# A change to a kernel

A Trainium2 kernel in raw Bass. Each change is traced through the code before it is run; then its result is given, and at the end why.

## The inputs

The reference program's inputs, by name, type and shape:

~~~text
x: float32 [6250, 512]
src: int32 [100000]
dst: int32 [100000]
L0_gnn_t_emb: float32 [256]
L0_gnn_W: float32 [512, 512]
L0_gnn_b: float32 [512]
L0_gnn_Wt: float32 [256, 512]
L0_gnn_bt: float32 [512]
L1_gnn_Wl1: float32 [512, 512]
L1_gnn_Wr1: float32 [512, 512]
L1_gnn_b1: float32 [512]
L1_gnn_Wl2: float32 [512, 512]
L1_gnn_Wr2: float32 [512, 512]
L1_gnn_b2: float32 [512]
~~~

## The kernel

This version passes the check below. Parts that the changes do not touch are left out, as marked.

~~~python
import concourse.bass as bass
from concourse import mybir
from contextlib import ExitStack
def gnn_resnorm(nc, x, src, dst, t_emb, w0, b0, wt, bt, wl1t, wr1t, b1, wl2t, wr2t, b2, out):
    fp32, f32r, bf16 = mybir.dt.float32, mybir.dt.float32r, mybir.dt.bfloat16
    i32, i16 = mybir.dt.int32, mybir.dt.int16
    ALU, ACT = mybir.AluOpType, mybir.ActivationFunctionType
    N, D = x.shape
    E = src.shape[0]
    P = 128
    T = -(-N // P)
    TAIL = N - (T - 1) * P
    KD = D // P
    KE = t_emb.shape[0] // P
    EPS = 1e-5
    TILE_BITS = 63
    assert T + 1 <= TILE_BITS
    CH = 2
    GROUP = CH * P
    SLOTS = 10
    HR = 5
    REAL = -(-E // GROUP)
    NG = REAL + 1
    NBLK = REAL // SLOTS
    TAIL_GROUP = NBLK * SLOTS
    assert REAL == TAIL_GROUP + 1 and NBLK % 2 == 1
    PLANES = 3
    NC = NG * CH
    QC = 7
    CQ = NC // QC
    NW = TAIL_GROUP // HR
    SB = -(-NG // P)
    PR = 2
    SORT_GAP = 6500
    FIN_LAG = 3
    DEV_LAG = FIN_LAG + 1
    NORM_LAG = DEV_LAG + 1
    STORE_LAG = NORM_LAG + 1
    ENDS = T - FIN_LAG - 1
    assert STORE_LAG == FIN_LAG + 3 and ENDS == T - 4
    ROOT_WINDOWS = 0.75 * NW
    ROOTS_DONE = 34
    assert ROOTS_DONE * SLOTS // HR > ROOT_WINDOWS + 2 * SLOTS // HR
    NL = 3
    EC = -(-E // P)
    TWOS = [(t, min(2, T // 7 - t % (T // 7))) for t in range(T) if t % (T // 7) % 2 == 0]
    HB = 34
    EPAD = NG * GROUP
    NB, BT = 7, T // 7
    assert EC % HB == 0 and NB * BT == T and EC // HB % 2 == 1
    assert CQ * QC == NC and CQ <= P and EPAD > P * EC
    ctx = ExitStack()
    with ctx:
        def sb(name, shape, dt, scope=ctx):
            return scope.enter_context(nc.sbuf_tensor(name, shape, dt))
        def pb(name, shape, dt):
            return ctx.enter_context(nc.psum_tensor(name, shape, dt))
        def sem(name):
            return ctx.enter_context(nc.semaphore(name))
        src_rows = nc.dram_tensor("src_rows", [NG, GROUP], i32, kind="Internal").ap()
        dst_rows = nc.dram_tensor("dst_rows", [NG, GROUP], i32, kind="Internal").ap()
        tables = [nc.dram_tensor(f"table{n}", [(T + (n == 0)) * P, PLANES * D], bf16, kind="Internal").ap() for n in range(NL)]
        rows32 = [nc.dram_tensor(f"rows32_{n}", [(T + 2) * P, D], fp32, kind="Internal").ap() for n in range(1, NL)]
        X = sb("X", [P, T, D], fp32)
        idx_tab = sb("idx_tab", [P, (NBLK + 1) * SLOTS * CH], fp32)
        dst_tab = sb("dst_tab", [P, NC], i16)
        dst_end = sb("dst_end", [P, CH], fp32)
        tile_base = sb("tile_base", [P, T + 1], fp32)
        ended = sb("ended", [1, 1 + NG], i32)
        halves = sb("halves", [1, 2 + NW], i32)
        end_at = sb("end_at", [1, T], i32)
        dst_rel = sb("dst_rel", [P, (NBLK + 1) * SLOTS * CH], bf16)
        rooted = sb("rooted", [1, 2 + NW], i32)
        b_all = sb("b_all", [P, D], fp32)
        ones = sb("ones", [P, P], fp32)
# ... lines 76 to 114 left out
        iota_s = sb("iota_s", [P, SB], fp32, mid)
# ... lines 116 to 118 left out
        rooted_w = sb("rooted_w", [P, 2], fp32, mid)
# ... lines 120 to 134 left out
        W = sb("W", [P, 2, KD, D], fp32)
# ... lines 136 to 140 left out
        hbuf = sb("hbuf", [P, D], fp32)
# ... lines 142 to 148 left out
        before = sb("before", [P, P], fp32, sort)
# ... lines 150 to 156 left out
        raw = sb("raw", [P, SLOTS, CH, PLANES * D], bf16)
# ... lines 158 to 174 left out
        S = {n: sem(n) for n in names}
# ... lines 176 to 178 left out
        own_planes = selfbuf[:, :].bitcast(bf16)
        def tile_of_x(t1):
            return X2[:, bass.ds(t1 * D - D, D)]
        def column(per_node, t1):
            return per_node[:, bass.ds(t1 - 1, 1)]
        def product(t1):
            return prod_ps[:, bass.ds((t1 % PR) * D, D)]
        def sums_of(L, t1, cols=D):
            return sum_ps[:, bass.ds(((t1 + T * L) % 2) * D, cols)]
        def drained(L, t1):
            return type(t1) is int and t1 >= ENDS + L
        def plane(L, t1, p, count=1):
            cols = slice(p * D, (p + count) * D)
            return raw[:, T - t1, 0, cols] if drained(L, t1) else planes[:, cols]
        def middles(L, t1):
            return L * (T - ENDS + 1) + t1 - (ENDS + L) + 1
        def remainder(L, t1):
            return raw[:, T - t1, 1, 0:2 * D].bitcast(fp32) if drained(L, t1) else hbuf[:, :]
        def hidden(t1):
            return raw[:, 6 + (T - t1) // 2, (T - t1) % 2, 0:2 * D].bitcast(fp32) if drained(1, t1) else hbuf[:, :]
        def ended_before(which, g, groups):
            return nc.values_load_multi_w_load_instructions(
                ended[0:1, bass.ds(g, groups + 1)], engines=[which], min_val=0, max_val=T,
                skip_runtime_bounds_check_because="a count of the T tiles, made by a sum of T comparisons")[1]
        def halves_before(which, b):
            return nc.values_load_multi_w_load_instructions(
                halves[0:1, bass.ds(b * (SLOTS // HR), SLOTS // HR + 1)], engines=[which], min_val=0, max_val=T,
                skip_runtime_bounds_check_because="a count of the T tiles, made by a sum of T comparisons")[1]
        def last_half(which):
            return nc.values_load_multi_w_load_instructions(
                halves[0:1, NW:NW + 2], engines=[which], min_val=0, max_val=T,
                skip_runtime_bounds_check_because="a count of the T tiles, made by a sum of T comparisons")[1]
        def rooted_before(which, b):
            return nc.values_load_multi_w_load_instructions(
                rooted[0:1, bass.ds(b * (SLOTS // HR), SLOTS // HR + 1)], engines=[which], min_val=0, max_val=T + 1,
                skip_runtime_bounds_check_because="held between 0 and T + 1 when it is made")[1]
        def lagged(t1, lag):
            return nc.s_assert_within(t1 - lag, 1, T, skip_runtime_bounds_check_because="the first tiles are left out")
        def each(eng, first, end, part, most=T):
            with eng.If(end > first):
                with eng.Fori(first & TILE_BITS, end) as t:
                    part(nc.s_assert_within(t + 1, 1, most, skip_runtime_bounds_check_because="a tile of the graph"))
                eng.nop()
        def load_columns(eng, buf, skip):
            for p0, p1 in ((0, P // 16 * 14), (P // 16 * 14, P - 1)):
                eng.dma_start(buf[p0:p1, :], dst[p0 * EC + skip:p1 * EC + skip].rearrange("(p c) -> p c", c=EC)
                              ).then_inc(S["dst_loaded"], 16)
            left = E - (P - 1) * EC - skip
            eng.dma_start(buf[P - 1:P, 0:left], dst[E - left:E].rearrange("(a c) -> a c", a=1)
                          ).then_inc(S["dst_loaded"], 16)
            eng.wait_ge(S["pad_made"], 1)
            eng.dma_start(buf[P - 1:P, left:EC], hpad[0:1, 0:EC - left]).then_inc(S["dst_loaded"], 16)
        @block.sync
        def _(sp):
            load_columns(sp, dst_nat, 0)
            full = E // GROUP * GROUP
            for rows, edges in ((src_rows, src), (dst_rows, dst)):
                flat = rows.rearrange("g e -> (g e)")
                sp.dma_start(flat[0:full].rearrange("(g e) -> g e", e=GROUP),
                             edges[0:full].rearrange("(g e) -> g e", e=GROUP)).then_inc(S["edges_copied"], 16)
                sp.dma_start(flat[full:E].rearrange("(a e) -> a e", a=1),
                             edges[full:E].rearrange("(a e) -> a e", a=1)).then_inc(S["edges_copied"], 16)
                sp.dma_start(flat[E:EPAD].rearrange("(a e) -> a e", a=1),
                             hpad[0:1, 0:EPAD - E]).then_inc(S["edges_copied"], 16)
            sp.wait_ge(S["consts_made"], 1)
            for rows, j in ((rows32[0], 0), (rows32[0], 1), (rows32[1], 0), (rows32[1], 1), (tables[0], 0)):
                to = rows[(T + j) * P:(T + j + 1) * P, :]
                zero = zeros[:, :]
                if rows is not tables[0]:
                    zero = zero.bitcast(fp32)
                width = zero.shape[1]
                sp.dma_start(to.rearrange("p (c e) -> p c e", e=width),
                             zero.unsqueeze(1).to_broadcast([P, to.shape[1] // width, width])
                             ).then_inc(S["zero_stored"], 16)
            sp.wait_ge(S["x_tail_zero"], 1)
            sp.dma_start(X[0:TAIL, T - 1, :], x[(T - 1) * P:N, :]).then_inc(S["x_loaded"], 16)
# ... lines 255 to 259 left out
            with sp.If(sp.value_load(unsorted[0:1, 0:1], min_val=0, max_val=EPAD) > 0):
                for rows, buf in ((src_rows, sort_src), (dst_rows, sort_dst)):
                    flat = rows.rearrange("g e -> (g e)")
                    sp.dma_start(buf[:, :],
# ... lines 264 to 278 left out
            def load_weights(n, w, done):
                sp.dma_start(W[:, n, :, :], w.rearrange("(k p) d -> p k d", p=P)).then_inc(S[done], 16)
            def load_bias(row):
                sp.dma_start(b_all[:, :], row.rearrange("(a d) -> a d", a=1).to_broadcast([P, D])
                             ).then_inc(S["b_loaded"], 16)
# ... lines 284 to 307 left out
                def landed(blk, n):
                    fills = NBLK + 1 if n == 0 else NBLK
                    sp.wait_ge(slot_full[n], blk * (16 * CH) + 16 * CH * (fills * L + 1))
                    sp.sem_inc(S["gathered"], 1)
# ... lines 312 to 322 left out
        def _(pool):
# ... lines 324 to 338 left out
            nc.gpsimd.iota(iota_row[:, :], [[1, P]], base=0, channel_multiplier=0,
                           allow_small_or_imprecise_dtypes=True).then_inc(S["consts_made"], 1)
            pool.wait_ge(S["consts_made"], 1)
            nc.gpsimd.affine_select(out=ident[:, :], in_=ident[:, :], compare_op=ALU.not_equal, fill=1.0, base=0,
                                    pattern=[[-1, P]], channel_multiplier=1).then_inc(S["consts_made"], 1)
            pool.wait_ge(S["hist_done"], 1)
            nc.gpsimd.iota(iota_t[:, :], [[1, T + 1]], base=0, channel_multiplier=0,
                           allow_small_or_imprecise_dtypes=True)
            nc.gpsimd.iota(iota_s[:, :], [[P, SB]], base=0, channel_multiplier=1,
                           allow_small_or_imprecise_dtypes=True).then_inc(S["consts_made"], 1)
            pool.wait_ge(S["order_known"], 1)
            with pool.If(pool.value_load(unsorted[0:1, 0:1], min_val=0, max_val=EPAD) > 0):
                nc.gpsimd.affine_select(out=before[:, :], in_=ones[:, :], compare_op=ALU.is_gt, fill=0.0, base=0,
                                        pattern=[[1, P]], channel_multiplier=-1)
                nc.gpsimd.affine_select(out=not_before[:, :], in_=ones[:, :], compare_op=ALU.is_ge, fill=0.0, base=0,
                                        pattern=[[-1, P]], channel_multiplier=1).then_inc(S["sort_consts"], 1)
                last_edge = pool.to_reg(E - 1)
                with pool.Fori(0, EC) as c:
                    pool.wait_ge(S["sort_placed"], c + 1)
                    for k, rows in enumerate((src_rows, dst_rows)):
                        pool.sem_inc(S["sort_taken"], 1)
                        nc.gpsimd.indirect_dma_start(
                            out=rows.rearrange("g (e a) -> (g e) a", a=1),
                            out_offset=bass.IndirectOffsetOnAxis(ap=place_i[:, 0:1], axis=0),
                            in_=edge_val[:, k:k + 1], in_offset=None,
                            bounds_check=last_edge, oob_is_err=False).then_inc(S["sort_scattered"], 16)
                pool.wait_ge(S["sort_done"], 2)
            pool.nop()
            pool.wait_ge(S["zero_stored"], 16 * 5)
            for L in range(NL):
                if L == 0:
                    pool.wait_ge(S["stage_stored0"], 16 * 4)
                    pool.wait_ge(S["stage_stored1"], 16 * 3)
                else:
                    pool.wait_ge(S["planes_stored"], 16 * (T * L + STORE_LAG + 1))
                def gather(blk, half, groups):
                    pool.wait_ge(S["idx_copied"], blk + ((NBLK + 1) * L + 1))
                    for n in range(groups):
                        pool.wait_ge(S["pe_done"], blk * SLOTS + (REAL * L + n + 1))
                        pool.sem_inc(S["slot_claimed"], 1)
                        for j in range(CH):
                            at = (half * SLOTS + n) * CH + j
                            nc.gpsimd.indirect_dma_start(
                                out=raw[:, n, j, :], out_offset=None, in_=tables[L][:, :],
                                in_offset=bass.IndirectOffsetOnAxis(ap=idx_ring[:, at:at + 1], axis=0),
                            ).then_inc(slot_full[n], 16)
                with pool.Fori(0, NBLK - 1, 2) as blk:
# ... lines 386 to 390 left out
        def _(dve):
            v = nc.vector
            count = [0]
            def link(ins):
                count[0] += 1
                ins.then_inc(S["chain"], 1)
                dve.wait_ge(S["chain"], count[0])
# ... lines 398 to 403 left out
            dve.sem_inc(S["split_step"], 2 * STORE_LAG)
# ... lines 405 to 418 left out
            def one_hots(b, half):
                dve.wait_ge(S["oh_used"], b + 1)
                lo_b = dst_lo[:, bass.ds(b * HB, HB)].unsqueeze(1).to_broadcast([P, P, HB])
                hi_b = dst_hi[:, bass.ds(b * HB, HB)].unsqueeze(1).to_broadcast([P, T, HB])
                v.tensor_tensor(oh_lo[:, half, :, :], iota_lo[:, :, :], lo_b, ALU.is_equal)
                v.tensor_tensor(oh_hi[:, half, :, :], iota_lo[:, 0:T, :], hi_b,
                                ALU.is_equal).then_inc(S["oh_ready"], 1)
# ... lines 426 to 433 left out
            link(v.tensor_scalar(rcnt[:, :], cnt[:, :], 1.0, None, ALU.max))
            v.tensor_scalar(dinv[:, :], cnt[:, :], 1.0, None, ALU.add).then_inc(S["deg_made"], 1)
            link(v.reciprocal(rcnt[:, :], rcnt[:, :]))
            dve.wait_ge(S["deg_made"], 2)
# ... lines 438 to 444 left out
            with dve.If(dve.value_load(unsorted[0:1, 0:1], min_val=0, max_val=EPAD) > 0):
# ... lines 446 to 452 left out
                v.tensor_scalar(sort_skip[:, :], sort_tile[:, :], 0.0, float(2 * EPAD), ALU.is_lt,
                                ALU.mult).then_inc(S["sort_done"], 1)
                dve.wait_ge(S["sort_done"], 1)
                with dve.Fori(0, EC) as c:
# ... lines 457 to 462 left out
                    v.tensor_tensor(sort_at[:, 0, :], aggT_ps[:, 0:T], grp_f[:, 0, :],
                                    ALU.add).then_inc(S["sort_read"], 1)
                    dve.wait_ge(S["sort_read"], c * 3 + 1)
                    v.scalar_tensor_tensor(sort_at[:, 1, :], sort_at[:, 0, :], 1.0, sort_oh[:, :], ALU.mult, ALU.mult,
                                           accum_out=place[:, :]).then_inc(S["sort_read"], 1)
                    dve.wait_ge(S["sort_read"], c * 3 + 2)
                    v.tensor_tensor(place_i[:, :], place[:, :], sort_skip[:, col],
                                    ALU.add).then_inc(S["sort_read"], 1)
                    dve.wait_ge(S["sort_read"], c * 3 + 3)
                    dve.sem_inc(S["sort_placed"], 1)
                    dve.wait_ge(S["sort_counted"], c + 1)
                    dve.wait_ge(S["sort_scattered"], (c + 1) * 32)
                dve.sem_inc(S["sort_done"], 1)
            dve.nop()
            link(v.tensor_copy(grp_i[:, 1, :], grp_f[:, 1, :]))
            link(v.tensor_scalar(grp_s[:, 1, :], grp_i[:, 1, :], 8, None, ALU.arith_shift_right))
            v.tensor_scalar(win_last[:, :], iota_s[:, 0:1], float(HR), float(HR - 1), ALU.mult, ALU.add)
            link(v.tensor_scalar(rooted_w[:, 1:2], iota_s[:, 0:1], -1.0 / ROOT_WINDOWS, 1.0 - 1.0 / ROOT_WINDOWS,
                                 ALU.mult, ALU.add))
            link(v.tensor_scalar(rooted_w[:, 1:2], rooted_w[:, 1:2], 0.0, None, ALU.max))
            link(v.tensor_tensor(rooted_w[:, 1:2], rooted_w[:, 1:2], rooted_w[:, 1:2], ALU.mult))
            link(v.tensor_scalar(rooted_w[:, 1:2], rooted_w[:, 1:2], float(-T), float(T + 1), ALU.mult, ALU.add))
            link(v.tensor_scalar(end_g[:, :], grp_s[:, 1, :], 0.0, float(REAL - 1), ALU.max, ALU.min))
            v.tensor_copy(end_at[0:1, :], end_g[0:1, :])
            for q in range(SB):
                v.tensor_scalar(pick[:, q, :], end_g[:, :], iota_s[:, q:q + 1], 0.0, ALU.is_le,
                                ALU.add, accum_out=ended_s[:, q:q + 1])
            link(v.tensor_scalar(pick[:, SB, :], end_g[:, :], win_last[:, :], 0.0, ALU.is_le, ALU.add,
                                 accum_out=ended_w[:, :]))
            v.tensor_copy(ended_h[:, :], ended_w[:, :])
            link(v.tensor_scalar(rooted_w[:, 0:1], ended_w[:, :], 1.0, rooted_w[:, 1:2], ALU.add, ALU.max))
            v.tensor_scalar(rooted_w[:, 0:1], rooted_w[:, 0:1], float(T + 1), None,
                            ALU.min).then_inc(S["ended_made"], 1)
            dve.wait_ge(S["rows_loaded"], 32)
            v.tensor_copy(drow_f[0:CQ, :, :], drow_nat[0:CQ, :, :])
            v.tensor_scalar(src_f[0:CQ, :, :], src_nat[0:CQ, :, :], 0.0, float(N - 1), ALU.max,
                            ALU.min).then_inc(S["rows_cast"], 1)
            def biases():
                dve.wait_ge(S["bias_ps"], 1)
                dve.wait_ge(S["consts_made"], 2)
                v.tensor_copy(ident_b[:, :], ident[:, :])
                v.tensor_copy(bin_row[0:1, :], selfT_ps[0:1, :]).then_inc(S["b0_made"], 1)
                dve.wait_ge(S["ended_ps"], 1)
                v.tensor_copy(ended[0:1, 1:1 + NG], hist_ps[0:1, 0:NG])
                v.tensor_copy(rooted[0:1, 1:2 + NW], aggT_ps[0:1, 0:1 + NW])
                v.tensor_copy(halves[0:1, 1:2 + NW], aggT_ps[0:1, P:P + 1 + NW])
                v.tensor_copy(ended_f[0:1, :], hist_ps[0:1, 0:SB * P]).then_inc(S["ended_copied"], 1)
            def edge_tables():
                dve.wait_ge(S["src_ps"], 1)
                v.tensor_copy(idx_tab[:, 0:4 * CQ], tmp_ps[0][:, 0:4 * CQ])
                v.tensor_copy(idx_tab[:, 4 * CQ:NC], tmp_ps[1][:, 0:NC - 4 * CQ]).then_inc(S["tabs_made"], 1)
                dve.wait_ge(S["dst_ps"], 1)
                v.tensor_copy(dst_f[:, 0:4 * CQ], tmp_ps[2][:, 0:4 * CQ])
                v.tensor_copy(dst_f[:, 4 * CQ:NC], tmp_ps[3][:, 0:NC - 4 * CQ]).then_inc(S["tabs_made"], 1)
                dve.wait_ge(S["tabs_made"], 2)
                link(v.tensor_copy(iota_ps[:, 0:P], iota_row[:, :]))
            def relative_targets():
                dve.wait_ge(S["tabs_made"], 2)
                dve.wait_ge(S["base_ps"], 1)
                v.tensor_copy(dst_tab[:, :], dst_f[:, :])
                v.tensor_copy(rel_f[:, 0:CH], dst_f[:, 0:CH])
                link(v.scalar_tensor_tensor(
                    rel_f[:, CH:NC].rearrange("p (g j) -> p g j", j=CH),
                    hist_ps[:, 0:NG - 1].unsqueeze(2).to_broadcast([P, NG - 1, CH]), -float(P),
                    dst_f[:, CH:NC].rearrange("p (g j) -> p g j", j=CH), ALU.mult, ALU.add))
                v.tensor_scalar(dst_rel[:, 0:NC], rel_f[:, :], -1.0, float(P), ALU.max,
                                ALU.min).then_inc(S["rel_made"], 1)
                dve.wait_ge(S["rel_made"], 1)
            def low_planes(n):
                first, many = TWOS[n]
                dve.wait_ge(S["middle_made"], n + 1)
                b, k = first // BT, first % BT
                v.tensor_tensor(stage[:, b % 2, k:k + many, 2, :], left_of[:, n % 2, 0:many, :],
                                stage[:, b % 2, k:k + many, 1, :], ALU.subtract).then_inc(S["staged"], 1)
# ... lines 537 to 557 left out
            def own_rows(L, r):
                with dve.If(r > 1):
                    prev = nc.s_assert_within(r - 1, 1, T, skip_runtime_bounds_check_because="round 1 is left out")
                    dve.wait_ge(S["root_ready"], r + (T + 1) * (L - 1))
                    if L == 1:
                        v.tensor_tensor(tile_of_x(prev), root_ps[:, :], b_all[:, :],
                                        ALU.add).then_inc(S["root_added"], 1)
                    else:
                        v.tensor_tensor(tile_of_x(prev), b_all[:, :], tile_of_x(prev),
                                        ALU.add).then_inc(S["b2_added"], 1)
                        dve.wait_ge(S["b2_added"], prev)
                        v.tensor_tensor(tile_of_x(prev), root_ps[:, :], tile_of_x(prev),
                                        ALU.add).then_inc(S["root_added"], 1)
                dve.nop()
            def finish(L, t1):
# ... lines 573 to 577 left out
                if L == 1:
                    v.tensor_tensor(tile_of_x(t1), product(t1), tile_of_x(t1), ALU.add).then_inc(S["prod_read"], 1)
                    return
                v.scalar_tensor_tensor(tile_of_x(t1), product(t1), 1.0, tile_of_x(t1), ALU.mult, ALU.add,
                                       accum_out=column(sums, t1)).then_inc(S["prod_read"], 1)
                dve.wait_ge(S["prod_read"], t1 + (T * L + PR + 1))
                v.tensor_scalar(column(sums, t1), column(sums, t1), -1.0 / D, None,
                                ALU.mult).then_inc(S["mean_ready"], 1)
            def norm(L, t1):
                ends = L // 2 * T
                dve.wait_ge(S["root_taken"], t1 + (ends + NORM_LAG))
                v.reciprocal(column(root, t1), column(root, t1)).then_inc(S["rstd_ready"], 1)
                dve.wait_ge(S["rstd_ready"], t1 + (ends + NORM_LAG))
                v.tensor_scalar(tile_of_x(t1), tile_of_x(t1), column(sums, t1), column(root, t1), ALU.add,
                                ALU.mult).then_inc(S["norm_ready"], 1)
            def split(L, t1):
                rows = tile_of_x(t1) if L == 0 else hidden(t1)
                tile = t1 + (T * L + STORE_LAG)
                dve.wait_ge(S["high_ready"], tile)
                if L == 1:
                    dve.wait_ge(S["h_ready"], t1 + (DEV_LAG + 1))
                    dve.wait_ge(S["h_stored"], t1 * 16 + (DEV_LAG + 1) * 16)
                dve.wait_ge(S["planes_ready"], tile)
                v.tensor_tensor(remainder(L, t1), rows, plane(L, t1, 0), ALU.subtract).then_inc(S["split_step"], 1)
                dve.wait_ge(S["split_step"], tile * 2 - 1)
                v.tensor_copy(plane(L, t1, 1), remainder(L, t1)).then_inc(S["split_step"], 1)
                dve.wait_ge(S["split_step"], tile * 2)
                v.tensor_tensor(plane(L, t1, 2), remainder(L, t1), plane(L, t1, 1),
                                ALU.subtract).then_inc(S["planes_ready"], 1)
            def take_high(L, t1):
                rows = tile_of_x(t1) if L == 0 else hidden(t1)
                dve.wait_ge(S["high_ready"], t1 + (T * L + STORE_LAG))
                if L == 1:
                    dve.wait_ge(S["h_ready"], t1 + (DEV_LAG + 1))
                v.tensor_tensor(remainder(L, t1), rows, plane(L, t1, 0), ALU.subtract).then_inc(S["split_step"], 2)
            def take_middle(L, t1):
                dve.wait_ge(S["mid_ready"], middles(L, t1))
                v.tensor_tensor(plane(L, t1, 2), remainder(L, t1), plane(L, t1, 1),
                                ALU.subtract).then_inc(S["planes_ready"], 1)
            for L in range(NL):
                if L == 2:
                    dve.wait_ge(S["x_reloaded"], 16 * T)
                if L > 0:
                    dve.wait_ge(S["b_loaded"], 16 * L)
                def tile_end(t1):
                    g = dve.value_load(end_at[0:1, bass.ds(t1 - 1, 1)], min_val=0, max_val=REAL - 1)
                    dve.wait_ge(S["next_used"], t1 + T * L)
                    v.tensor_copy(dst_end[:, :], dst_tab[:, bass.ds(g * CH, CH)]).then_inc(S["end_copied"], 1)
                    dve.wait_ge(S["end_copied"], t1 + T * L)
                    for j in range(CH):
# ... lines 628 to 630 left out
                    if L == 0:
                        v.tensor_tensor(tile_of_x(t1), selfT_ps[:, :], tile_of_x(t1),
                                        ALU.add).then_inc(S["x_biased"], 1)
                    with dve.If(t1 > FIN_LAG):
                        finish(L, lagged(t1, FIN_LAG))
# ... lines 636 to 645 left out
                def half_block(which, cols, done):
                    dve.wait_ge(S["pe_done"], done)
                    v.tensor_tensor(
                        oh[:, which * HR:(which + 1) * HR, :, :].rearrange("p n j e -> p (n j) e"),
                        iota_ps[:, 0:P].unsqueeze(1).to_broadcast([P, HR * CH, P]),
                        dst_rel[:, cols].unsqueeze(2).to_broadcast([P, HR * CH, P]),
                        ALU.is_equal).then_inc(S["oh_made"], HR)
                def groups(b):
                    ends = halves_before(mybir.EngineType.DVE, b)
                    if L > 0:
                        rounds = rooted_before(mybir.EngineType.DVE, b)
                    for half in range(2):
                        if L > 0:
                            each(dve, rounds[half], rounds[half + 1], lambda r: own_rows(L, r), T + 1)
                        each(dve, ends[half], ends[half + 1], tile_end)
                        half_block(1 - half, bass.ds(b * (SLOTS * CH) + (half + 1) * HR * CH, HR * CH),
                                   b * SLOTS + (REAL * L + (half + 2) * HR))
# ... lines 663 to 709 left out
        def _(act):
            a = nc.scalar
            act.sem_inc(S["h_stored"], 16 * (DEV_LAG + 1))
            act.sem_inc(S["planes_stored"], 16 * (STORE_LAG + 1))
            act.sem_inc(S["high_ready"], STORE_LAG)
            act.sem_inc(S["aggT_ready"], 1)
            act.sem_inc(S["agg_ready"], 1)
            act.sem_inc(S["h_ready"], DEV_LAG + 1)
# ... lines 718 to 725 left out
            def middle_planes(n):
                first, many = TWOS[n]
                b, k = first // BT, first % BT
                act.wait_ge(S["left_made"], n + 1)
                a.activation(stage[:, b % 2, k:k + many, 1, :], left_of[:, n % 2, 0:many, :],
                             ACT.Copy).then_inc(S["middle_made"], 1)
            for n, (first, many) in enumerate(TWOS):
                b = first // BT
# ... lines 734 to 742 left out
            def next_indices(to_half, of_block):
                a.activation(idx_ring[:, bass.ds(to_half * (SLOTS * CH), SLOTS * CH)],
                             idx_tab[:, bass.ds(of_block * (SLOTS * CH), SLOTS * CH)],
                             ACT.Copy).then_inc(S["idx_copied"], 1)
            for blk in range(2):
                next_indices(blk, blk)
# ... lines 749 to 752 left out
            def take_transposed(L, t1):
                act.wait_ge(S["aggT_done"], t1 + T * L)
                a.activation(aggT[:, :], aggT_ps[:, :], ACT.Copy).then_inc(S["aggT_ready"], 1)
            def tile_end(L, t1):
                scale = (dinv, rcnt, rcnt)[L]
# ... lines 758 to 766 left out
                a.activation(agg[:, :], sums_of(L, t1), ACT.Copy,
                             scale=scale[:, bass.ds(t1 - 1, 1)]).then_inc(S["agg_ready"], 1)
                if L == 0:
                    act.dma_start(own_planes, tables[0][bass.ds(t1 * P, P), :]).then_inc(S["self_loaded"], 16)
                if L == 1:
                    with act.If(t1 > DEV_LAG):
                        high_plane(L, lagged(t1, DEV_LAG))
                    act.nop()
                    return
                with act.If(t1 > DEV_LAG):
                    deviation(L, lagged(t1, DEV_LAG))
                act.nop()
                if L == 0:
                    with act.If(t1 > NORM_LAG):
                        high_plane(L, lagged(t1, NORM_LAG))
                    act.nop()
                else:
                    with act.If(t1 > STORE_LAG):
                        store(lagged(t1, STORE_LAG))
                    act.nop()
            def own_rows(L, r):
                act.wait_ge(S["selfT_done"], r + (T + 2) * (L - 1))
                a.activation(selfT[:, :], selfT_ps[:, :], ACT.Copy).then_inc(S["selfT_ready"], 1)
                act.dma_start(selfbuf[:, 0:D], rows32[L - 1][bass.ds(r * P, P), :]).then_inc(S["self_loaded"], 16)
            def deviation(L, t1):
                act.wait_ge(S["mean_ready"], t1 + (L // 2 * T + DEV_LAG))
                junk = selfT if L == 0 else hbuf
                a.activation(junk[:, :], tile_of_x(t1), ACT.Square, bias=column(sums, t1),
                             accum_out=column(sqsum, t1)).then_inc(S["squares_made"], 1)
                act.wait_ge(S["squares_made"], t1 + (L // 2 * T + DEV_LAG))
                a.activation(column(root, t1), column(sqsum, t1), ACT.Sqrt, scale=1.0 / D,
                             bias=eps[:, 0:1]).then_inc(S["root_taken"], 1)
            def high_plane(L, t1):
                tile = t1 + (T * L + STORE_LAG)
                if not drained(L, t1):
                    act.wait_ge(S["planes_stored"], tile * 16)
                elif t1 == ENDS + L:
                    act.wait_ge(S["pe_done"], REAL * (L + 1) + SLOTS)
                if L == 0:
                    act.wait_ge(S["norm_ready"], t1 + STORE_LAG)
                    a.activation(plane(L, t1, 0), tile_of_x(t1), ACT.Copy).then_inc(S["high_ready"], 1)
                    act.dma_start(rows32[0][bass.ds(t1 * P - P, P), :], tile_of_x(t1)).then_inc(S["x_stored"], 16)
                    return
                act.wait_ge(S["prod_read"], t1 + (T * L + PR + 1))
                if not drained(L, t1):
                    act.wait_ge(S["planes_ready"], tile)
                a.activation(hidden(t1), tile_of_x(t1), ACT.Relu).then_inc(S["h_ready"], 1)
                a.activation(plane(L, t1, 0), tile_of_x(t1), ACT.Relu).then_inc(S["high_ready"], 1)
                act.wait_ge(S["h_ready"], t1 + (DEV_LAG + 1))
                act.dma_start(rows32[1][bass.ds(t1 * P - P, P), :], hidden(t1)).then_inc(S["h_stored"], 16)
                act.wait_ge(S["high_ready"], tile)
                act.dma_start(tile_of_x(t1), rows32[0][bass.ds(t1 * P - P, P), :]).then_inc(S["x_reloaded"], 16)
            def middle_plane(L, t1):
                act.wait_ge(S["split_step"], (t1 + T * L + STORE_LAG) * 2)
                a.activation(plane(L, t1, 1), remainder(L, t1), ACT.Copy).then_inc(S["mid_ready"], 1)
            def store_planes(L, t1):
                act.wait_ge(S["planes_ready"], t1 + (T * L + STORE_LAG + 1))
                act.dma_start(tables[L + 1][bass.ds(t1 * P - P, P), :],
                              plane(L, t1, 0, PLANES)).then_inc(S["planes_stored"], 16)
            def store(t1):
                act.wait_ge(S["norm_ready"], t1 + (T + STORE_LAG))
                full = nc.s_assert_within(t1, 1, T - 1, skip_runtime_bounds_check_because="not the last tile")
                act.dma_start(out[bass.ds(full * P - P, P), :], tile_of_x(full)).then_inc(S["out_stored"], 16)
            for L in range(NL):
                if L == 1:
                    act.wait_ge(S["x_stored"], 16 * T)
                    act.wait_ge(S["self_loaded"], 16 * (T + 1))
                elif L == 2:
                    act.wait_ge(S["h_stored"], 16 * (T + DEV_LAG + 1))
                    act.wait_ge(S["selfT_done"], T + 2)
                if L == 0:
                    act.dma_start(own_planes, tables[0][0:P, :]).then_inc(S["self_loaded"], 16)
                else:
                    act.dma_start(selfbuf[:, 0:D], rows32[L - 1][0:P, :]).then_inc(S["self_loaded"], 16)
                def groups(b):
                    ends = halves_before(mybir.EngineType.Activation, b)
                    if L > 0:
                        rounds = rooted_before(mybir.EngineType.Activation, b)
                    for half in range(2):
                        if L > 0:
                            each(act, rounds[half], rounds[half + 1], lambda r: own_rows(L, r), T + 1)
                        each(act, ends[half], ends[half + 1], lambda t1: tile_end(L, t1))
                    act.wait_ge(S["gathered"], b * SLOTS + (REAL * L + SLOTS))
                    next_indices(b % 2, (b + 2) % (NBLK + 1))
# ... lines 851 to 871 left out
                elif L == 0:
# ... lines 873 to 892 left out
                    store_planes(L, T)
                else:
                    deviation(L, T - 3)
                    store(T - 5)
                    take_transposed(L, T)
                    deviation(L, T - 2)
                    store(T - 4)
                    deviation(L, T - 1)
                    store(T - 3)
                    store(T - 2)
                    store(T - 1)
                    deviation(L, T)
            act.wait_ge(S["norm_ready"], 2 * T + STORE_LAG)
            act.dma_start(out[(T - 1) * P:N, :], X[0:TAIL, T - 1, :]).then_inc(S["out_stored"], 16)
            act.wait_ge(S["out_stored"], 16 * T)
            act.wait_ge(S["self_loaded"], 16 * ((T + 1) + 2 * (T + 2)))
        @block.tensor
        def _(pe):
            mm = nc.tensor.matmul
            def clear(bank, cols):
                return mm(bank[:, 0:cols], zeros[:, :], zeros[:, 0:1].to_broadcast([P, cols]), start=True, stop=False,
                          skip_group_check=True)
            pe.sem_inc(S["oh_used"], 2)
            pe.sem_inc(S["root_added"], 1)
            pe.sem_inc(S["root_ready"], 1)
# ... lines 918 to 924 left out
            def count(b, half):
                pe.wait_ge(S["oh_ready"], b + 1)
                for c in range(HB):
                    last = mm(hist_ps[:, 0:T], oh_lo[:, half, :, c], oh_hi[:, half, :, c], start=False, stop=False,
                              skip_group_check=True)
                last.then_inc(S["oh_used"], 1)
# ... lines 931 to 958 left out
            nc.tensor.transpose(aggT_ps[0:1, P:2 * P], ended_h[:, :], ident[:, :])
            nc.tensor.transpose(aggT_ps[0:1, 0:P], rooted_w[:, 0:1], ident[:, :]).then_inc(S["ended_ps"], 1)
            pe.wait_ge(S["ended_copied"], 1)
            mm(hist_ps[:, 0:SB * P], ones[0:1, :], ended_f[0:1, :], start=True, stop=True).then_inc(S["base_ps"], 1)
# ... lines 963 to 969 left out
            def tile_end(L, n, t1):
# ... lines 971 to 977 left out
                else:
                    mm(sums_of(L, t1, 1), zeros[:, :], zeros[:, 0:1], start=False, stop=True,
                       skip_group_check=True).then_inc(S["sum_ready"], 1)
                pe.wait_ge(S["next_made"], tile)
                pe.wait_ge(S["agg_ready"], tile)
                add_rows(sums_of(L, t1 + 1), oh_next, n, True).then_inc(S["next_used"], 1)
                with pe.If(t1 > 2):
# ... lines 985 to 989 left out
            def transpose_sum():
                for k in range(KD):
                    last = nc.tensor.transpose(aggT_ps[:, k * P:(k + 1) * P], agg[:, k * P:(k + 1) * P], ident[:, :])
                last.then_inc(S["aggT_done"], 1)
            def weigh(L, t1):
                pe.wait_ge(S["wl_loaded"], 16 * (L + 1))
                pe.wait_ge(S["prod_read"], t1 + (T * L + 1))
                pe.wait_ge(S["aggT_ready"], t1 + (T * L + 1))
                by_weights(product(t1), aggT, 0, S["prod_ready"])
            def add_rows(bank, of, n, fresh):
                for j in range(CH):
                    for p in range(PLANES):
                        last = mm(bank, of[:, j, :], raw[:, n, j, p * D:(p + 1) * D], start=fresh, stop=False,
                                  skip_group_check=True)
                        fresh = False
                return last
            def by_weights(out_ps, xT, n, done):
                for k in range(KD):
                    last = mm(out_ps, xT[:, k * P:(k + 1) * P], W[:, n, k, :], start=(k == 0),
                              stop=(k == KD - 1))
                last.then_inc(done, 1)
            def own_rows(L, r):
                pe.wait_ge(S["root_added"], r + (T * (L - 1) + FIN_LAG))
                pe.wait_ge(S["selfT_ready"], r + (T + 1) * (L - 1))
                by_weights(root_ps[:, :], selfT, 1, S["root_ready"])
                pe.wait_ge(S["self_loaded"], (r + (T + 1 + (T + 2) * (L - 1) + 1)) * 16)
                transpose_own()
            def transpose_own():
                for k in range(KD):
                    last = nc.tensor.transpose(selfT_ps[:, k * P:(k + 1) * P], selfbuf[:, k * P:(k + 1) * P],
                                               ident[:, :])
                last.then_inc(S["selfT_done"], 1)
            clear(sums_of(0, 1), D)
            for L in range(NL):
                if L == 0:
                    pe.wait_ge(S["b0_made"], 1)
                else:
                    pe.wait_ge(S["wr_loaded"], 16 * L)
                    pe.wait_ge(S["self_loaded"], (T + 1 + (T + 2) * (L - 1) + 1) * 16)
                    transpose_own()
                def groups(b):
                    ends = ended_before(mybir.EngineType.PE, b * SLOTS, SLOTS)
                    if L > 0:
                        rounds = rooted_before(mybir.EngineType.PE, b)
                    for n in range(SLOTS):
                        if L > 0 and n % HR == 0:
                            each(pe, rounds[n // HR], rounds[n // HR + 1], lambda r: own_rows(L, r), T + 1)
                        group(b * SLOTS + n, n, ends[n], ends[n + 1])
                def group(g, n, first, end):
                    pe.wait_ge(S["oh_made"], g + (HR * (NW + 1) * L + 1))
                    pe.wait_ge(S["gathered"], g + (REAL * L + 1))
                    with pe.If(end > first):
                        add_rows(sums_of(L, first + 1), oh[:, n, :, :], n, False)
                        with pe.Fori(first & TILE_BITS, end) as t:
                            tile_end(L, n, nc.s_assert_within(
                                t + 1, 1, T, skip_runtime_bounds_check_because="a tile of the graph"))
                        mm(sums_of(L, end + 1, 1), zeros[:, :], zeros[:, 0:1], start=False, stop=False,
                           skip_group_check=True).then_inc(S["pe_done"], 1)
# ... lines 1048 to 1058 left out
_INS = ['x', 'src', 'dst', 'L0_gnn_t_emb', 'L0_gnn_W', 'L0_gnn_b', 'L0_gnn_Wt', 'L0_gnn_bt', 'L1_gnn_Wl1', 'L1_gnn_Wr1',
        'L1_gnn_b1', 'L1_gnn_Wl2', 'L1_gnn_Wr2', 'L1_gnn_b2']
_TRANSPOSED = ('L1_gnn_Wl1', 'L1_gnn_Wr1', 'L1_gnn_Wl2', 'L1_gnn_Wr2')
def build(nc, arrays):
    args = [nc.dram_tensor(f"in_{n}", arrays[f"in_{n}"].shape, mybir.dt.from_np(arrays[f"in_{n}"].dtype),
                           kind="ExternalInput").ap() for n in _INS]
    out = nc.dram_tensor("out_0", arrays["in_x"].shape, mybir.dt.float32, kind="ExternalOutput").ap()
    gnn_resnorm(nc, *args, out)
def kernel(**inputs):
    import numpy as np
    import concourse.bacc as bacc
    from concourse.bass_utils import run_bass_kernel_spmd
    nc = bacc.Bacc("TRN2", target_bir_lowering=False, num_devices=1)
    arrays = {}
    for n in _INS:
        w = np.asarray(inputs[n])
        arrays[f"in_{n}"] = np.ascontiguousarray(w.T if n in _TRANSPOSED else w)
    build(nc, arrays)
    return run_bass_kernel_spmd(nc, [arrays], core_ids=[0]).results[0]["out_0"]
~~~

## The check

Each version is built for the chip and then run in the instruction-level simulator with its race detector on. The run must end, and the outputs must be finite and agree with the reference within bounds. A version can fail by a data race, a semaphore race, a deadlock, NaN or inf, wrong values, a read of memory that it has not written, or a refusal by the build. The simulator fills memory that was never written with NaN and refuses most reads of bytes that still belong to an earlier tile. The race detector takes semaphore waits and drains, with what follows from them, as order. Queue order serves between TensorE's matmuls and transposes, except in the row-tile case below; on another engine it does not order a compute instruction's write after an earlier compute instruction's read, whatever the distance. It also counts as data races, when nothing orders them, two engines on one PSUM bank and 32-partition quadrant, reads included; two matmuls from different row tiles of one tiling mode into one bank and quadrant; and two Pool instructions in which different Q7 cores both read or both write the same 16 partitions, the cores being counted from each operand's start partition. A wait on an engine's compute instruction covers its earlier compute instructions. Most reads of SBUF or PSUM bytes last written under another tensor's name are refused, padding included.

## Change 1, to the kernel above

~~~diff
--- before.py
+++ after.py
@@ -38,9 +38,8 @@
     STORE_LAG = NORM_LAG + 1
     ENDS = T - FIN_LAG - 1
     assert STORE_LAG == FIN_LAG + 3 and ENDS == T - 4
-    ROOT_WINDOWS = 0.75 * NW
-    ROOTS_DONE = 34
-    assert ROOTS_DONE * SLOTS // HR > ROOT_WINDOWS + 2 * SLOTS // HR
+    ROOTS_DONE = 28
+    assert ROOTS_DONE * SLOTS // HR > T + 1 + 2 * SLOTS // HR
     NL = 3
     EC = -(-E // P)
     TWOS = [(t, min(2, T // 7 - t % (T // 7))) for t in range(T) if t % (T // 7) % 2 == 0]
@@ -60,7 +59,7 @@
         src_rows = nc.dram_tensor("src_rows", [NG, GROUP], i32, kind="Internal").ap()
         dst_rows = nc.dram_tensor("dst_rows", [NG, GROUP], i32, kind="Internal").ap()
         tables = [nc.dram_tensor(f"table{n}", [(T + (n == 0)) * P, PLANES * D], bf16, kind="Internal").ap() for n in range(NL)]
-        rows32 = [nc.dram_tensor(f"rows32_{n}", [(T + 2) * P, D], fp32, kind="Internal").ap() for n in range(1, NL)]
+        rows32 = [nc.dram_tensor(f"rows32_{n}", [(T + 3) * P, D], fp32, kind="Internal").ap() for n in range(1, NL)]
         X = sb("X", [P, T, D], fp32)
         idx_tab = sb("idx_tab", [P, (NBLK + 1) * SLOTS * CH], fp32)
         dst_tab = sb("dst_tab", [P, NC], i16)
@@ -193,7 +192,9 @@
         def middles(L, t1):
             return L * (T - ENDS + 1) + t1 - (ENDS + L) + 1
         def remainder(L, t1):
-            return raw[:, T - t1, 1, 0:2 * D].bitcast(fp32) if drained(L, t1) else hbuf[:, :]
+            if drained(L, t1):
+                return raw[:, T - t1, 1, 0:2 * D].bitcast(fp32)
+            return tile_of_x(t1) if L == 1 else hbuf[:, :]
         def hidden(t1):
             return raw[:, 6 + (T - t1) // 2, (T - t1) % 2, 0:2 * D].bitcast(fp32) if drained(1, t1) else hbuf[:, :]
         def ended_before(which, g, groups):
@@ -241,7 +242,7 @@
                 sp.dma_start(flat[E:EPAD].rearrange("(a e) -> a e", a=1),
                              hpad[0:1, 0:EPAD - E]).then_inc(S["edges_copied"], 16)
             sp.wait_ge(S["consts_made"], 1)
-            for rows, j in ((rows32[0], 0), (rows32[0], 1), (rows32[1], 0), (rows32[1], 1), (tables[0], 0)):
+            for rows, j in [(rows, j) for rows in rows32 for j in range(3)] + [(tables[0], 0)]:
                 to = rows[(T + j) * P:(T + j + 1) * P, :]
                 zero = zeros[:, :]
                 if rows is not tables[0]:
@@ -364,7 +365,7 @@
                             bounds_check=last_edge, oob_is_err=False).then_inc(S["sort_scattered"], 16)
                 pool.wait_ge(S["sort_done"], 2)
             pool.nop()
-            pool.wait_ge(S["zero_stored"], 16 * 5)
+            pool.wait_ge(S["zero_stored"], 16 * 7)
             for L in range(NL):
                 if L == 0:
                     pool.wait_ge(S["stage_stored0"], 16 * 4)
@@ -477,11 +478,7 @@
             link(v.tensor_copy(grp_i[:, 1, :], grp_f[:, 1, :]))
             link(v.tensor_scalar(grp_s[:, 1, :], grp_i[:, 1, :], 8, None, ALU.arith_shift_right))
             v.tensor_scalar(win_last[:, :], iota_s[:, 0:1], float(HR), float(HR - 1), ALU.mult, ALU.add)
-            link(v.tensor_scalar(rooted_w[:, 1:2], iota_s[:, 0:1], -1.0 / ROOT_WINDOWS, 1.0 - 1.0 / ROOT_WINDOWS,
-                                 ALU.mult, ALU.add))
-            link(v.tensor_scalar(rooted_w[:, 1:2], rooted_w[:, 1:2], 0.0, None, ALU.max))
-            link(v.tensor_tensor(rooted_w[:, 1:2], rooted_w[:, 1:2], rooted_w[:, 1:2], ALU.mult))
-            link(v.tensor_scalar(rooted_w[:, 1:2], rooted_w[:, 1:2], float(-T), float(T + 1), ALU.mult, ALU.add))
+            link(v.tensor_scalar(rooted_w[:, 1:2], iota_s[:, 0:1], 1.0, float(T + 1), ALU.add, ALU.min))
             link(v.tensor_scalar(end_g[:, :], grp_s[:, 1, :], 0.0, float(REAL - 1), ALU.max, ALU.min))
             v.tensor_copy(end_at[0:1, :], end_g[0:1, :])
             for q in range(SB):
@@ -596,11 +593,10 @@
                 dve.wait_ge(S["high_ready"], tile)
                 if L == 1:
                     dve.wait_ge(S["h_ready"], t1 + (DEV_LAG + 1))
-                    dve.wait_ge(S["h_stored"], t1 * 16 + (DEV_LAG + 1) * 16)
                 dve.wait_ge(S["planes_ready"], tile)
                 v.tensor_tensor(remainder(L, t1), rows, plane(L, t1, 0), ALU.subtract).then_inc(S["split_step"], 1)
                 dve.wait_ge(S["split_step"], tile * 2 - 1)
-                v.tensor_copy(plane(L, t1, 1), remainder(L, t1)).then_inc(S["split_step"], 1)
+                v.tensor_scalar(plane(L, t1, 1), remainder(L, t1), 1.0, None, ALU.mult).then_inc(S["split_step"], 1)
                 dve.wait_ge(S["split_step"], tile * 2)
                 v.tensor_tensor(plane(L, t1, 2), remainder(L, t1), plane(L, t1, 1),
                                 ALU.subtract).then_inc(S["planes_ready"], 1)
@@ -785,9 +781,9 @@
                         store(lagged(t1, STORE_LAG))
                     act.nop()
             def own_rows(L, r):
-                act.wait_ge(S["selfT_done"], r + (T + 2) * (L - 1))
+                act.wait_ge(S["selfT_done"], r + ((T + 2) * (L - 1) + 1))
                 a.activation(selfT[:, :], selfT_ps[:, :], ACT.Copy).then_inc(S["selfT_ready"], 1)
-                act.dma_start(selfbuf[:, 0:D], rows32[L - 1][bass.ds(r * P, P), :]).then_inc(S["self_loaded"], 16)
+                act.dma_start(selfbuf[:, 0:D], rows32[L - 1][bass.ds(r * P + P, P), :]).then_inc(S["self_loaded"], 16)
             def deviation(L, t1):
                 act.wait_ge(S["mean_ready"], t1 + (L // 2 * T + DEV_LAG))
                 junk = selfT if L == 0 else hbuf
@@ -810,12 +806,14 @@
                 act.wait_ge(S["prod_read"], t1 + (T * L + PR + 1))
                 if not drained(L, t1):
                     act.wait_ge(S["planes_ready"], tile)
+                    act.wait_ge(S["h_stored"], t1 * 16 + DEV_LAG * 16)
                 a.activation(hidden(t1), tile_of_x(t1), ACT.Relu).then_inc(S["h_ready"], 1)
                 a.activation(plane(L, t1, 0), tile_of_x(t1), ACT.Relu).then_inc(S["high_ready"], 1)
                 act.wait_ge(S["h_ready"], t1 + (DEV_LAG + 1))
                 act.dma_start(rows32[1][bass.ds(t1 * P - P, P), :], hidden(t1)).then_inc(S["h_stored"], 16)
-                act.wait_ge(S["high_ready"], tile)
-                act.dma_start(tile_of_x(t1), rows32[0][bass.ds(t1 * P - P, P), :]).then_inc(S["x_reloaded"], 16)
+                if drained(L, t1):
+                    act.wait_ge(S["high_ready"], tile)
+                    reload(t1)
             def middle_plane(L, t1):
                 act.wait_ge(S["split_step"], (t1 + T * L + STORE_LAG) * 2)
                 a.activation(plane(L, t1, 1), remainder(L, t1), ACT.Copy).then_inc(S["mid_ready"], 1)
@@ -823,6 +821,10 @@
                 act.wait_ge(S["planes_ready"], t1 + (T * L + STORE_LAG + 1))
                 act.dma_start(tables[L + 1][bass.ds(t1 * P - P, P), :],
                               plane(L, t1, 0, PLANES)).then_inc(S["planes_stored"], 16)
+                if L == 1 and not drained(L, t1):
+                    reload(t1)
+            def reload(t1):
+                act.dma_start(tile_of_x(t1), rows32[0][bass.ds(t1 * P - P, P), :]).then_inc(S["x_reloaded"], 16)
             def store(t1):
                 act.wait_ge(S["norm_ready"], t1 + (T + STORE_LAG))
                 full = nc.s_assert_within(t1, 1, T - 1, skip_runtime_bounds_check_because="not the last tile")
@@ -833,11 +835,14 @@
                     act.wait_ge(S["self_loaded"], 16 * (T + 1))
                 elif L == 2:
                     act.wait_ge(S["h_stored"], 16 * (T + DEV_LAG + 1))
-                    act.wait_ge(S["selfT_done"], T + 2)
+                    act.wait_ge(S["self_loaded"], 16 * (T + 1 + T + 3))
                 if L == 0:
                     act.dma_start(own_planes, tables[0][0:P, :]).then_inc(S["self_loaded"], 16)
                 else:
                     act.dma_start(selfbuf[:, 0:D], rows32[L - 1][0:P, :]).then_inc(S["self_loaded"], 16)
+                    act.wait_ge(S["selfT_done"], (T + 2) * (L - 1) + 1)
+                    a.activation(selfT[:, :], selfT_ps[:, :], ACT.Copy).then_inc(S["selfT_ready"], 1)
+                    act.dma_start(selfbuf[:, 0:D], rows32[L - 1][P:2 * P, :]).then_inc(S["self_loaded"], 16)
                 def groups(b):
                     ends = halves_before(mybir.EngineType.Activation, b)
                     if L > 0:
@@ -905,7 +910,7 @@
             act.wait_ge(S["norm_ready"], 2 * T + STORE_LAG)
             act.dma_start(out[(T - 1) * P:N, :], X[0:TAIL, T - 1, :]).then_inc(S["out_stored"], 16)
             act.wait_ge(S["out_stored"], 16 * T)
-            act.wait_ge(S["self_loaded"], 16 * ((T + 1) + 2 * (T + 2)))
+            act.wait_ge(S["self_loaded"], 16 * ((T + 1) + 2 * (T + 3)))
         @block.tensor
         def _(pe):
             mm = nc.tensor.matmul
@@ -1010,9 +1015,9 @@
                 last.then_inc(done, 1)
             def own_rows(L, r):
                 pe.wait_ge(S["root_added"], r + (T * (L - 1) + FIN_LAG))
-                pe.wait_ge(S["selfT_ready"], r + (T + 1) * (L - 1))
+                pe.wait_ge(S["selfT_ready"], r + (T + 2) * (L - 1))
                 by_weights(root_ps[:, :], selfT, 1, S["root_ready"])
-                pe.wait_ge(S["self_loaded"], (r + (T + 1 + (T + 2) * (L - 1) + 1)) * 16)
+                pe.wait_ge(S["self_loaded"], (r + (T + 1 + (T + 3) * (L - 1) + 1)) * 16)
                 transpose_own()
             def transpose_own():
                 for k in range(KD):
@@ -1025,7 +1030,7 @@
                     pe.wait_ge(S["b0_made"], 1)
                 else:
                     pe.wait_ge(S["wr_loaded"], 16 * L)
-                    pe.wait_ge(S["self_loaded"], (T + 1 + (T + 2) * (L - 1) + 1) * 16)
+                    pe.wait_ge(S["self_loaded"], (T + 1 + (T + 3) * (L - 1) + 1) * 16)
                     transpose_own()
                 def groups(b):
                     ends = ended_before(mybir.EngineType.PE, b * SLOTS, SLOTS)
~~~

### Trace

1. The hunks, in order.
- Constants: `ROOT_WINDOWS` goes, `ROOTS_DONE` becomes 28, and the assert changes.
- `rows32` grows to T+3 tiles. The zero stores go from five to seven, and Pool's wait on `zero_stored` becomes 16*7.
- `remainder` for L=1, not drained, is now `tile_of_x(t1)` instead of `hbuf`.
- `rooted_w[:, 1:2]` is one linear instruction instead of four.
- `split` loses its `h_stored` wait, and a `tensor_copy` becomes a `tensor_scalar` by 1.0.
- ACT `own_rows` waits one transpose later and loads one row tile further.
- `high_plane` gains an `h_stored` wait. Its reload is kept there only for drained tiles; the others reload in `store_planes`.
- ACT's layer start gains a wait, a copy to `selfT` and a second load. The L=2 start waits on `self_loaded` instead of `selfT_done`.
- The `selfT_ready` and `self_loaded` constants follow on ACT and PE.

2. Constants. The new assert gives 56 > T+5, so T <= 50, and T is a multiple of 7. The layout asserts fit, for example, T=49, NBLK=39, NW=78. Then 56 > 54 holds. `ROOTS_DONE` stays even and below NBLK. Its use is in lines left out.

3. Round schedule. `iota_s[:, 0:1]` holds partition w, so the column is min(w+1, T+1): 1, 2, ..., 50 from w=49 on. It is then raised to `ended_w + 1` and capped at T+1. Every value is an exact integer, and the sequence does not fall. Window 0 runs round 1, window 1 round 2, window 49 round 50, in block 24 at the latest, before block 28. Round t+1 still precedes or shares the window of tile t's end, because the maximum with `ended_w + 1` stays. `win_last` is unlinked, but a later linked instruction's wait covers it. The `link` count is kept in Python, so three fewer links leave no wrong constant.

4. Zero stores. The list yields six `rows32` tiles plus one of `tables[0]`, j=0: seven DMAs, matching 16*7. `to` for j=2 is rows (T+2)*P to (T+3)*P, within the new shape. The highest ACT load is r=T+1, row r*P+P = (T+2)*P: the last tile, zeroed. Pool waits for all seven before any gather, and ACT waits on `gathered` long before round T-1, which first reads a zero tile. Any other wait on `zero_stored` would be in lines left out.

5. Does the own-row pipeline stay ordered? For L=1, with base T+1 = 50 loads:
- ACT issues load 0, count 51. PE waits (T+1+0+1)*16 = 51*16 and transposes; `selfT_done` = 1.
- ACT waits 1, copies `selfT_ps` to `selfT` (`selfT_ready` 1), and issues load 1 into `selfbuf`, whose reader has finished.
- PE round 1 waits `selfT_ready` 1, multiplies, waits `self_loaded` (1+51)*16 = 52*16, which is load 1, then transposes: `selfT_done` = 2. The ready count also shows ACT has left `selfT_ps`.
- ACT round 1 waits 1+1 = 2. The transpose follows the multiplication in PE order, so `selfT` is free. It copies and loads row tile 2.
- Middle, r=25: PE needs ready 25 and load 25 (count 76). ACT needs done 26 and issues load 26.
- Last, r=50: PE needs ready 50 and load 50, and gives done 51. ACT waits 51, copies (ready 51 = T+2), and issues load 51, so the layer has 52 = T+3 loads.
Only one load is in flight at a time, so no partial increments of two DMAs mix on `self_loaded`.

6. Layer change. The removed wait `selfT_done >= T+2` protected `selfbuf`. ACT's round T+1 now waits r+1 = T+2 itself. The unread load 51 is covered by the new wait 16*(T+1+T+3). L=2 then has load 0 at 103; PE waits T+1+T+3+1 = 103. ACT waits done (T+2)+1 = 52; PE round 1 waits ready 1+51 = 52. The end wait, 50+2*52 = 154 loads, agrees.

7. Could ACT's new wait at the layer start deadlock? PE's first transpose needs `wr_loaded` and load 0, already issued. ACT's earlier work precedes load 0 in program order in both versions. Block 0 formerly began with the same wait through round 1: the old formula gave at least round 2 by window 0 with NW=78. Thus the wait moves only past the layer-start code. The weights for L=2 depend on rounds finished by block 24; SP's exact wait is left out.

8. `selfT` was junk for L=0 deviations. Each of those is followed on ACT by a wait on `squares_made`, so the new first copy is ordered after them. For L=2 the junk is `hbuf`.

9. The remainder in X. For t1 at L=1, ACT reads X twice into `hbuf` and `planes`, and `high_ready` comes from the second. DVE waits `high_ready` and `h_ready` before overwriting X, so the ACT reads are finished. Steps two and three wait on `split_step` 2*tile-1 and 2*tile. The last increments `planes_ready`.

10. `hbuf`. DVE now only reads it, so the store DMA no longer conflicts there. ACT's next write needs both the DVE read and the store to end. It waits `planes_ready` >= tile, and `h_stored` >= t1*16+64. The start value is 80; after t1-1 stores it is 80+16*(t1-1) = 16*t1+64, an exact fit. For t1=1 it is 80, already there. Before ACT reaches that wait only t1-1 stores have been issued, so no other increment can meet it.

11. Who relied on the removed DVE `h_stored` wait? `middles` counts drained tiles T-4..T at L=0 and T-3..T at L=1, which points to `take_high` and `take_middle` for them, with no `h_stored` wait before either. L=2's junk use of `hbuf` is after ACT's full wait on `h_stored`. Callers in DVE's tail are left out.

12. Reload. For tiles not drained, `store_planes` waits `planes_ready` tile+1, so DVE's write and both reads of X are finished when the reload DMA is issued. Tiles T-3..T reload in `high_plane` after `high_ready`, since their remainder is in `raw`. Every tile reloads once: 16*T, which DVE waits for at L=2. An integer t1=T-4 is not drained at L=1 (T-4 < T-3), so it reloads with its store. `rows32[0]` was complete at `x_stored` 16*T. `reload` is defined before any call runs.

13. Operands. The `tensor_scalar` by 1.0 reads fp32 SBUF and writes bf16 SBUF, legal on VectorE. The two-input subtracts all start at partition 0, so the quadrant hazard described by the Trainium skill's VectorE page does not arise. SBUF does not grow.

14. Weighing. No visible count is off by one. The riskiest new access is DVE's write of the remainder into X between ACT's relu and the reload DMA; `high_ready` closes the front and `planes_ready` in `store_planes` the back. What remains are waits in lines left out. The forecast is a pass.

Verdict before the run: it passes the check (chance of passing: 83 in 100).

### Result

The version passed the check. It also gave the right result on a Trainium2 chip.

## Why change 1 passed

A near version failed with a semaphore race:

~~~text
SemaphoreRace: Activation (I-4324) waits for semaphore $158 h_stored >= 816, which can be met by Activation (I-4304) (incremented it to 816) and also by Activation (I-4318) (incremented it to 848): on hardware the wait may pass after either.
~~~

From that version to this one (the hunks that bear on the fault; one other is left out):

~~~diff
--- before.py
+++ after.py
@@ -193,5 +193,9 @@
             return L * (T - ENDS + 1) + t1 - (ENDS + L) + 1
         def remainder(L, t1):
-            return raw[:, T - t1, 1, 0:2 * D].bitcast(fp32) if drained(L, t1) else hbuf[:, :]
+            if drained(L, t1):
+                return raw[:, T - t1, 1, 0:2 * D].bitcast(fp32)
+            return tile_of_x(t1) if L == 1 else hbuf[:, :]
+        def hidden(t1):
+            return raw[:, 6 + (T - t1) // 2, (T - t1) % 2, 0:2 * D].bitcast(fp32) if drained(1, t1) else hbuf[:, :]
         def ended_before(which, g, groups):
             return nc.values_load_multi_w_load_instructions(
@@ -593,10 +597,10 @@
                 v.tensor_tensor(remainder(L, t1), rows, plane(L, t1, 0), ALU.subtract).then_inc(S["split_step"], 1)
                 dve.wait_ge(S["split_step"], tile * 2 - 1)
-                v.tensor_copy(plane(L, t1, 1), remainder(L, t1)).then_inc(S["split_step"], 1)
+                v.tensor_scalar(plane(L, t1, 1), remainder(L, t1), 1.0, None, ALU.mult).then_inc(S["split_step"], 1)
                 dve.wait_ge(S["split_step"], tile * 2)
                 v.tensor_tensor(plane(L, t1, 2), remainder(L, t1), plane(L, t1, 1),
                                 ALU.subtract).then_inc(S["planes_ready"], 1)
             def take_high(L, t1):
-                rows = tile_of_x(t1)
+                rows = tile_of_x(t1) if L == 0 else hidden(t1)
                 dve.wait_ge(S["high_ready"], t1 + (T * L + STORE_LAG))
                 if L == 1:
@@ -803,8 +807,12 @@
                 if not drained(L, t1):
                     act.wait_ge(S["planes_ready"], tile)
-                a.activation(tile_of_x(t1), tile_of_x(t1), ACT.Relu).then_inc(S["h_ready"], 1)
+                    act.wait_ge(S["h_stored"], t1 * 16 + DEV_LAG * 16)
+                a.activation(hidden(t1), tile_of_x(t1), ACT.Relu).then_inc(S["h_ready"], 1)
+                a.activation(plane(L, t1, 0), tile_of_x(t1), ACT.Relu).then_inc(S["high_ready"], 1)
                 act.wait_ge(S["h_ready"], t1 + (DEV_LAG + 1))
-                a.activation(plane(L, t1, 0), tile_of_x(t1), ACT.Copy).then_inc(S["high_ready"], 1)
-                act.dma_start(rows32[1][bass.ds(t1 * P - P, P), :], tile_of_x(t1)).then_inc(S["h_stored"], 16)
+                act.dma_start(rows32[1][bass.ds(t1 * P - P, P), :], hidden(t1)).then_inc(S["h_stored"], 16)
+                if drained(L, t1):
+                    act.wait_ge(S["high_ready"], tile)
+                    reload(t1)
             def middle_plane(L, t1):
                 act.wait_ge(S["split_step"], (t1 + T * L + STORE_LAG) * 2)
@@ -814,7 +822,8 @@
                 act.dma_start(tables[L + 1][bass.ds(t1 * P - P, P), :],
                               plane(L, t1, 0, PLANES)).then_inc(S["planes_stored"], 16)
-                if L == 1:
-                    act.wait_ge(S["h_stored"], t1 * 16 + (DEV_LAG + 1) * 16)
-                    act.dma_start(tile_of_x(t1), rows32[0][bass.ds(t1 * P - P, P), :]).then_inc(S["x_reloaded"], 16)
+                if L == 1 and not drained(L, t1):
+                    reload(t1)
+            def reload(t1):
+                act.dma_start(tile_of_x(t1), rows32[0][bass.ds(t1 * P - P, P), :]).then_inc(S["x_reloaded"], 16)
             def store(t1):
                 act.wait_ge(S["norm_ready"], t1 + (T + STORE_LAG))
~~~

The delicate point is `h_stored`, on which the stores of all tiles into `rows32[1]` count. The checker's rule, in the near version's message, is that a wait must not be satisfiable by an increment it did not count, unless that increment is ordered after the wait or after the increments that the wait counted. The Trainium skill's DMA page adds why: two DMAs in flight on one semaphore can fill each other's count.

In the near version `tile_of_x(t1)` was both the store's source and the reload's target, so `store_planes` waited for `t1 * 16 + (DEV_LAG + 1) * 16`. The value 816 gives t1 = 46, and 848 is two stores later, t1 = 48. Likely T = 49, so 46 is T-3, the first drained tile, and the stores of 47 and 48 were issued before its wait.

In this version the store reads `hidden(t1)`. For drained tiles that is `raw`, so `reload(t1)` needs only `high_ready`, which covers both relu reads of X, and no `h_stored` wait remains for it. For the other tiles `hidden` is the single `hbuf`; the wait `t1 * 16 + DEV_LAG * 16` stands before tile t1's own store. The start value 80 plus 16*(t1-1) is exactly that number, and no later store has been issued. Their reload follows the `planes_ready` wait in `store_planes`, after DVE has finished with the remainder in X.

The original kernel also stored from `hidden` and reloaded after `high_ready`.

The trace in hindsight. The forecast was right. Step 10 decided it, with 80+16*(t1-1) = 16*t1+64 and only t1-1 stores issued; step 12 placed the two reloads. Step 10 is false in "DVE now only reads it": at L=0 `remainder` still returns `hbuf[:, :]` for tiles not drained, so `split` writes it there; DVE only reads `hbuf` at L=1. Step 12 rests the drained reload on "their remainder is in `raw`" and leaves unsaid that the store's source, `hidden`, is there too, which is what makes an `h_stored` wait needless. Steps 2, 4, 7 and 11 leaned on left-out lines, and T=49 and NBLK=39 were examples. The pass settles the doubts about DVE's tail and SP's weight wait for this run's input.

To carry over. When a DMA store's wait is moved or dropped, count how many stores on that semaphore can have been issued before the wait, separately for the steady loop and for the drained tiles at the end. Then check which buffer each store still reads when its old source is overwritten.
